# A change to a kernel

A Trainium2 kernel in raw Bass. Each change is traced through the code before it is run; then its result is given, and at the end why.

## The inputs

From the reference program:

~~~python
kernel_name = 'mk_prb_d2_jaxref_r8_9c1601'
~~~

The reference program's inputs, by name, type and shape:

~~~text
L0_attn_hidden_states: float32 [2, 1024, 256]
L0_attn_q_w: float32 [256, 256]
L0_attn_q_b: float32 [256]
L0_attn_k_w: float32 [256, 256]
L0_attn_k_b: float32 [256]
L0_attn_v_w: float32 [256, 256]
L0_attn_v_b: float32 [256]
L0_attn_o_w: float32 [256, 256]
L0_attn_o_b: float32 [256]
L0_ffn_W_up: float32 [1024, 256]
L0_ffn_W_gate: float32 [1024, 256]
L0_ffn_W_down: float32 [256, 1024]
L1_attn_q_w: float32 [256, 256]
L1_attn_k_w: float32 [256, 256]
L1_attn_v_w: float32 [256, 256]
L1_attn_q_b: float32 [256]
L1_attn_k_b: float32 [256]
L1_attn_v_b: float32 [256]
L1_attn_out_w: float32 [256, 256]
L1_attn_out_b: float32 [256]
L1_ffn_SU_ug: float32 [256]
L1_ffn_SU_dp: float32 [1024]
L1_ffn_Wscale_ug: float32 [2048]
L1_ffn_Wscale_dp: float32 [256]
L1_ffn_W_up: float32 [1024, 256]
L1_ffn_W_gate: float32 [1024, 256]
L1_ffn_W_down: float32 [256, 1024]
~~~

## The kernel

This version passes the check below. Parts that the changes do not touch are left out, as marked.

~~~python
from contextlib import ExitStack
from itertools import chain, islice
import concourse.bass as bass
from concourse import mybir
F32 = mybir.dt.float32
F32R = mybir.dt.float32r
ALU = mybir.AluOpType
ACT = mybir.ActivationFunctionType
AX = mybir.AxisListType
NT = 2048
NCH = 4
KB = 1024
NP, LAG = 16, 2
EARLY, MOST = 106, 3
PROJECT = (56, 112, 120)
FIRST = 12
RATE0 = 0.8
COST = {"v": 0.7, "ln_turn": 1.0, **{n + a: 0.7 for n in ("gate", "up", "down") for a in ("", "_a")}}
APART = 2.06
COLS = dict(qb0=(0, 2), qb1=(2, 2), kb1=(4, 2), vb1=(6, 2), suu=(8, 2), sud=(10, 8), wsu=(18, 8), wsg=(26, 8), eps5=(34, 1))
NCOL = 35
SEMAPHORES = """
init lns lnv lnd lnr lnn lnb lnh lnl bx fold w0h w0l sus
ta ts tc tl tp tt suh sgd
kvp kvz kvv kvm kve kvk kvo kvs
qp qn qr qe qg
an ard arr aa av ah al ao xa x0 x1
g u t v1 ue h hh hl d
# ... lines 29 to 35 stand in the diff
oe0 oe1 num0 num1 rc0 rc1 rs0 rs1 late0 late1 late2 late3 wl y
""".split()
class Ring:
    def __init__(self, slots):
        self.slots, self.i = list(slots), -1
    def next(self):
        self.i = (self.i + 1) % len(self.slots)
        return self.slots[self.i]
    def pair(self):
        if self.i % 2 == 0:
            self.next()
        b = self.next()
        self.next()
        return b
def work_order():
    order = []
    def put(*piece):
        order.append(piece)
    ps, pf = Ring([0, 1]), Ring([3, 4, 5])
    def layernorm(n, ring):
        put("ln_stats", n)
        yield
        put("ln_norm", n)
        yield
        put("ln_turn", n, ring.next(), ring.next())
        yield
    def weave(main, side, rate):
        due = 0.0
        for _ in main:
            due += rate
            while due >= 1:
                due -= 1
                next(side, None)
    def ternary(n):
        put("tern_abs", n)
        yield
        yield
        put("tern_scale", n, ps.next())
        yield
        put("tern_cut", n, 0)
        yield
        put("tern_cut", n, 1)
# ... lines 78 to 172 left out
    def side0():
        bf = 0
        for n, _ in enumerate(attention0()):
# ... lines 176 to 205 left out
    def main(layer):
        norm = iter(())
        for c in range(NCH):
            for k, _ in enumerate(ffn(layer, c)):
# ... lines 210 to 254 left out
    def half_tile(ring):
        k = next(halves, None)
# ... lines 257 to 273 left out
    def rows(p, ring):
# ... lines 275 to 277 left out
        done.add(p)
# ... lines 279 to 281 left out
    for k, _ in enumerate(main(1)):
# ... lines 283 to 304 left out
                tile(ps)
                tile(ps)
                apart -= APART
            seen = len(order)
    put("load_exp")
    put("load_wl")
    st, mxr = Ring([0, 1, 2, 3]), Ring([4, 5, 6])
    plan = {}
    def later(s, *piece):
        plan.setdefault(s, []).append(piece)
    projecting = {s + i for s in PROJECT for i in range(8)}
    halves = iter(range(2 * next(tiles), 32 * NP))
    if EARLY // 16 - 1 not in done:
        ready.append((1, EARLY // 16 - 1))
    s, loaded, kept = 0, 2, 0
    while s < 8 * NP + LAG or any(k >= s for k in plan):
        live = s < 8 * NP
        for piece in plan.get(s, []):
            if piece[0] == "recip":
                p = piece[1]
                put(*piece)
                if p == NP - 2:
                    later(s + 1, "join")
                elif p % 4 == 3:
                    g = p // 4
                    later(s + 6, "times", g)
                    later(s + 9, "high", g)
                    later(s + 11, "low", g)
                    for i in range(8):
                        later(PROJECT[g] + i, "project", g, i // 2, i % 2)
            elif piece[0] in ("times", "high", "low", "join"):
                put(*piece)
        if live:
            put("scores", s, 0, st.pair())
            for _ in range(kept):
                half_tile(mxr)
        for piece in plan.get(s, []):
            if piece[0] == "project":
                if piece[3] == 0:
                    held = mxr.next()
                put(*piece, held)
        if 0 <= s - LAG < 8 * NP:
# ... lines 347 to 353 stand in the diff
                later(s + (6 if p < NP - 2 else 1), "recip", p)
        if live:
            put("scores", s, 1, st.pair())
            free = MOST if s not in projecting else 0
            if ready and ready[0][0] <= s:
                rows(ready.pop(0)[1], mxr)
                free -= 1
            kept = min(free, 1)
            for _ in range(free - kept):
                half_tile(mxr)
        if loaded < NP and s >= 8 * (loaded - 1) - 1 and loaded in done:
            put("load_s", loaded)
            loaded += 1
        s += 1
    return order
def program(nc, x_d, wa0, tern, wa1, wo1, wf1, cols_d, bkv_d, cos_d, sin_d, had_d, mask_d, ident_d, pad_d, sel_d, wl_d, ob_d, wsd_d, y_d):
    with ExitStack() as ctx:
        base = -(-nc.sbuf_base // 32) * 32
        def sb(name, kb, shape, dt=F32):
            return nc.alloc_sbuf_tensor_at(name, shape, dt, offset=base + int(kb * KB))
        q = {n: ctx.enter_context(nc.semaphore(f"s_{n}")) for n in SEMAPHORES}
        d = {n: ctx.enter_context(nc.semaphore(f"d_{n}")) for n in DMAS}
        X = sb("X", 0, [128, 16, 256])
        COS = sb("COS", 16, [128, 1024])
        SIN = sb("SIN", 20, [128, 1024])
        cols = sb("cols", 24, [128, NCOL])
        s16 = sb("s16", 24.25, [128, 16])
        HAD = sb("HAD", 24.5, [128, 128])
        HADN = sb("HADN", 25, [128, 128])
        IDN = sb("IDN", 25.5, [128, 128])
        MASK = sb("MASK", 26, [128, 128])
        ONES = sb("ONES", 27, [128, 128])
        mx = [sb(f"mx{i}", 27.5 + i / 8, [128, 2, 8, 2]) for i in range(2)]
        mxc = [sb(f"mxc{i}", 27.8125 + i / 16, [128, 16]) for i in range(2)]
        s16b = sb("s16b", 27.75, [128, 8])
        VBB = sb("VBB", 206, [128, 2, 128])
        mrow = [sb(f"mrow{i}", 206 + i / 2, [16, 128], F32R) for i in range(2)]
        XH = sb("XH", 28, [128, 2, NT], F32R)
        XL = sb("XL", 44, [128, 2, NT], F32R)
        W0H = sb("W0H", 60, [128, 2, 1024], F32R)
        W0L = sb("W0L", 68, [128, 2, 1024], F32R)
        W1H = sb("W1H", 60, [128, 2, 768], F32R)
        W1L = sb("W1L", 66, [128, 2, 768], F32R)
        WOH = sb("WOH", 80, [128, 2, 256], F32R)
        WOL = sb("WOL", 82, [128, 2, 256], F32R)
# ... lines 399 to 404 left out
        ve = [sb(f"ve{i}", 132 + 1.25 * i, [128, 2, 129]) for i in range(4)]
        kvb = [sb(f"kvb{i}", 137 + i * 0.5625, [128, 136]) for i in range(2)]
        zs = [sb(f"zs{i}", 139 + 2 * i, [128, 512]) for i in range(2)]
        at = [sb(f"at{i}", 143 + i, [128, 256]) for i in range(4)]
        AH = sb("AH", 147, [128, 2, 512], F32R)
        AL = sb("AL", 151, [128, 2, 512], F32R)
        BKV = sb("BKV", 204, [128, 512])
        UGH = sb("UGH", 108, [128, 2, 2048], F32R)
        UGL = sb("UGL", 124, [128, 2, 2048], F32R)
        DH = sb("DH", 140, [128, 8, 256], F32R)
        DL = sb("DL", 148, [128, 8, 256], F32R)
        hh = [sb(f"hh{i}", (156, 158, 160, 76)[i], [128, 512], F32R) for i in range(4)]
        hl = [sb(f"hl{i}", (162, 164, 166, 78)[i], [128, 512], F32R) for i in range(4)]
        us = [sb(f"us{i}", (156, 158, 160, 76)[i], [128, 512]) for i in range(4)]
        sg = [sb(f"sg{i}", 168 + 2 * i, [128, 512]) for i in range(3)]
        stg = [sb(f"stg{i}", 174 + 8 * i, [128, 2048]) for i in range(2)]
        XC = [sb(f"XC{i}", (190, 194, 156, 160)[i], [128, 4, 256]) for i in range(4)]
        XD = [sb(f"XD{i}", (16, 20, 198)[i], [128, 4, 256]) for i in range(3)]
        stg2 = sb("stg2", 190, [128, 2048])
        OB = sb("OB", 202, [128, 256])
        WSD = sb("WSD", 203, [128, 256])
        rz = [sb(f"rz{i}", 207 + i / 8, [128, 2, 8]) for i in range(2)]
        bst = [sb(f"bst{i}", 207.25 + i / 8, [128, 4, 6]) for i in range(2)]
        mv = [sb(f"mv{i}", 207.5 + i / 32, [128, 4, 2]) for i in range(2)]
        rstd = [sb(f"rstd{i}", 207.5625 + i / 32, [128, 4]) for i in range(2)]
        rots = [[sb(f"rot{b}{i}", (190, 84)[b] + 2 * i, [128, 512]) for i in range(4)] for b in range(2)]
        spls = [[sb(f"spl{b}{i}", (174, 92)[b] + 2 * i, [128, 512], F32R) for i in range(4)] for b in range(2)]
        VV = sb("VV", 174, [128, 16 * 272 + 16])
        KM = [sb(f"KM{i}", (100, 104)[i], [128, 1024], F32R) for i in range(2)]
        QM = [sb(f"QM{i}", (72, 192)[i], [128, 1024], F32R) for i in range(2)]
        KS = [sb(f"KS{i}", (196, 84)[i], [128, 1024], F32R) for i in range(2)]
        QS = [sb(f"QS{i}", (200, 60)[i], [128, 1024], F32R) for i in range(2)]
        P = [sb(f"P{i}", 108 + 8 * i, [128, 2048]) for i in range(4)]
        OE = [sb(f"OE{i}", 140 + 2 * i, [128, 512]) for i in range(2)]
        NUM = [sb(f"NUM{i}", 28 + 4 * i, [128, 1024]) for i in range(2)]
        DEN = [sb(f"DEN{i}", 36 + 4 * i, [128, 1024]) for i in range(2)]
        OH = [sb(f"OH{i}", 44 + 4 * i, [128, 1024], F32R) for i in range(2)]
        OL = [sb(f"OL{i}", 52 + 4 * i, [128, 1024], F32R) for i in range(2)]
        SEL = sb("SEL", 146, [128, 128])
        WLR = sb("WLR", 144, [128, 2, 256])
        WLH = sb("WLH", 76, [128, 2, 256], F32R)
# ... lines 446 to 451 stand in the diff
        scr_q, scr_k = (nc.dram_tensor(n, (16, 64, NT), F32).ap() for n in ("scr_q", "scr_k"))
        scr_o = nc.dram_tensor("scr_o", (16, 4, 32, 512), F32).ap()
        scr_r = nc.dram_tensor("scr_r", (16, 4, 512), F32).ap()
        TERN = (TU, TG, TD)
        su, sgt, sdn, sgd, suh = (s16[:, i:i + 1] for i in (3, 4, 5, 6, 7))
        def col(name, i=0):
            a = COLS[name][0] + i
            return cols[:, a:a + 1]
        def r32(ap):
            return ap.bitcast(F32)
        def chunk(c):
            return slice(c * 512, (c + 1) * 512)
        def flat(t):
            return t[:, :, :].rearrange("p k n -> p (k n)")
        def ln_buffer(n):
            return XC[n] if n < 4 else XD[min(n - 4, 2)]
        def half_chunk(c, m):
            return X[:, 4 * c + 2 * m:4 * c + 2 * m + 2, :].rearrange("p t d -> p (t d)")
        def over_tiles(row, n):
            return row[:, :].rearrange("p (o d) -> p o d", o=1).broadcast_to([128, n, 256])
        def v_head(tt, h):
            return VV[:, 272 * tt + 17 * h:272 * tt + 17 * h + 32]
        def heads(p):
            b, j = divmod(p, 8)
            return slice(2 * j, 2 * j + 2), slice(b * 1024, (b + 1) * 1024)
        def slot_value(p):
            return 16 * (p // 2 + 1)
        STAGE = {"wa0": (0, 16), "tern0": (1, 16), "tern1": (0, 32), "tern2": (1, 32), "down": (0, 48), "wa1": (1, 64),
                 "up": (0, 64), "gate": (1, 80)}
        def o_slots(p):
            if p == NP - 2:
                return ("late0", 16), ("late1", 64), ("late2", 16), ("late3", 16)
            o, g = p % 2, p // 4
            i = g % 2
            n = 16 * (p // 2 + 1)
            done = 64 * (4 * (g // 2) + p % 4 + 1)
            return (f"oe{o}", n), (f"num{i}", done), (f"rc{o}", n), (f"rs{o}", n)
        order = work_order()
        block = ctx.enter_context(nc.Block())
        def way_out(e, p):
            (s_o, n_o), (s_n, _), (s_r, _), _ = o_slots(p)
            i, o = p // 4 % 2, p % 2
            e.dma_start(scr_o[p].rearrange("c k n -> (c k) n"), OE[o][:, :]).then_inc(d[s_o], 16)
# ... lines 495 to 499 left out
            if p > 7:
                e.wait_ge(q["gl"], p // 4 - 1)
# ... lines 502 to 505 left out
        def recip_out(e, p):
# ... lines 507 to 511 left out
            for h in range(2):
                row = 32 * (p % 4) + 16 * h
                e.dma_start(DEN[i][row:row + 16, :].rearrange("r (a n) -> r a n", a=2),
                            scr_r[p, 2 * h:2 * h + 2, :].rearrange("(o a) n -> o a n", o=1).broadcast_to([16, 2, 512])).then_inc(d[s_n], 16)
        @block.sync
        def _(e):
# ... lines 518 to 533 left out
            def load_down():
# ... lines 535 to 537 left out
                e.dma_start(scr_q[:, 48:64, :], pad_d[0:1].broadcast_to([16, 16, NT])).then_inc(d["pad"], 16)
                e.dma_start(scr_k[:, 48:64, :], pad_d[1:2].broadcast_to([16, 16, NT])).then_inc(d["pad"], 16)
# ... lines 540 to 564 left out
            def load_m(p):
# ... lines 566 to 575 left out
                hs, ts = heads(p)
                e.dma_start(r32(QM[p % 2][:, :]), scr_q[hs, :, ts]).then_inc(d[f"qm{p % 2}"], 16)
                e.dma_start(r32(KM[p % 2][:, :]), scr_k[hs, :, ts]).then_inc(d[f"km{p % 2}"], 16)
            def max_rows(p, b):
                hs, ts = heads(p)
                e.wait_ge(q["ma"], p + 1)
                e.dma_start(scr_q[hs, 48, ts].rearrange("h (q n) -> h q n", n=128), r32(mrow[p % 2][:, :])).then_inc(d[f"m{p % 2}"], 16)
            def load_s(p):
# ... lines 584 to 594 left out
                hs, ts = heads(p)
                e.dma_start(r32(QS[p % 2][:, :]), scr_q[hs, :, ts]).then_inc(d[f"qs{p % 2}"], 16)
                e.dma_start(r32(KS[p % 2][:, :]), scr_k[hs, :, ts]).then_inc(d[f"ks{p % 2}"], 16)
            def load_wl():
                e.wait_ge(q["d"], 64)
                e.dma_start(SEL[:, :], sel_d).then_inc(d["wl"], 16)
                e.dma_start(WLR[:, :, :], wl_d).then_inc(d["wl"], 16)
# ... lines 602 to 612 left out
            def last(banks):
                for i in range(2):
                    for cc in range(2):
                        ts = slice(8 + 4 * cc + 2 * i, 10 + 4 * cc + 2 * i)
                        e.wait_ge(q["ly"], 2 * i + cc + 1)
                        e.dma_start(y_d[:, ts, :], X[:, ts, :]).then_inc(d["y"], 16)
            parts = {f.__name__: f for f in (start, load_wa0, load_ob1, tern_abs, load_down, load_cs, load_wa1, load_up, load_gate, qk_split, load_m, load_s, max_rows,
                                             load_wl, out, recip, project, last)}
# ... lines 621 to 625 left out
        def _(e):
            freed = {}
            def claim(b):
                if b in freed:
                    e.wait_ge(*freed[b])
            def claim_pair(b):
                claim(b)
                if freed.get(b + 1) != freed.get(b):
                    claim(b + 1)
            def sums(out, pairs, start=True, stop=True):
                for j, (l, r) in enumerate(pairs):
                    i = e.matmul(out, l, r, start=start and j == 0, stop=stop and j == len(pairs) - 1)
                return i
            def two_tiles(out, r, pairs, first, last):
                for j, (l, x) in enumerate(pairs):
                    i = e.matmul(out[:, r * 256:r * 256 + 256], l, x, start=first and r == 0 and j == 0, stop=last and j == len(pairs) - 1,
                                 skip_group_check=True)
                return i
            def three(wh, wl, xh, xl):
                return [(wh, xh), (wh, xl), (wl, xh)]
            def wide(w_h, w_l, m0, c):
                ms = slice(m0, m0 + 128)
# ... lines 648 to 653 left out
            def ln_turn(n, *banks):
                for b in banks:
                    claim(b)
# ... lines 657 to 659 left out
                for k, b in enumerate(banks):
                    for t in range(4):
                        i = e.transpose(bank[b][:, t * 128:(t + 1) * 128], ln_buffer(n)[:, t, k * 128:(k + 1) * 128], IDN[:, :])
                    i.then_inc(q["lnb"], 1)
                    freed[b] = q["lnl"], 2 * n + k + 1
            def tern_scale(n, b):
                claim(b)
# ... lines 667 to 669 left out
                e.matmul(bank[b][:, 0:1], ONES[:, :], s16[:, n:n + 1], start=True, stop=True).then_inc(q["ts"], 1)
                freed[b] = q["tc"], n + 1
            def kv_in(tt, b):
                tk = slice(tt * 128, (tt + 1) * 128)
                claim(b)
# ... lines 675 to 693 left out
            def q0(c, m, b):
                ms = slice(m * 128, (m + 1) * 128)
                claim(b)
# ... lines 697 to 699 left out
            def att_n(tt, b):
                ts = slice(tt * 128, (tt + 1) * 128)
                claim(b)
                e.wait_ge(q["kvs"], tt // 8 + 1)
                e.wait_ge(q["qg"], 2 * (tt // 4) + 2)
                for g in range(2):
                    i = e.matmul(bank[b][:, g * 136:(g + 1) * 136], QP[:, g, ts], kvb[g][:, :], start=True, stop=True)
                i.then_inc(q["an"], 1)
                freed[b] = q["aa"], tt + 1
            def att_t(c, m, b):
                h = 2 * c + m
                claim(b)
                e.wait_ge(q["aa"], 2 * h + 2)
                for k in range(2):
                    for t in range(2):
                        i = e.transpose(bank[b][:, k * 256 + t * 128:k * 256 + (t + 1) * 128], at[(2 * h + t) % 4][:, k * 128:(k + 1) * 128], IDN[:, :])
                i.then_inc(q["av"], 1)
                freed[b] = q["al"], h + 1
            def att_b(c, m, b):
                claim(b)
                e.wait_ge(q["al"], 2 * c + m + 1)
                for t in (2 * m, 2 * m + 1):
                    ts = slice(t * 128, (t + 1) * 128)
                    i = sums(bank[b][:, t % 2 * 256:t % 2 * 256 + 256],
                             [x for k in range(2) for x in ((AH[:, k, ts], W0H[:, k, 768:1024]), (AH[:, k, ts], W0L[:, k, 768:1024]),
                                                            (AL[:, k, ts], W0H[:, k, 768:1024]))])
                i.then_inc(q["ao"], 1)
                freed[b] = q["xa"], 2 * c + m + 1
            def add_vb(b):
                claim(b)
# ... lines 730 to 734 left out
            def prep_down(n, b):
                claim(b)
# ... lines 737 to 739 left out
            def prep_ug(u, b):
# ... lines 741 to 743 left out
                hs = slice(h * 512, (h + 1) * 512)
                claim(b)
# ... lines 746 to 751 left out
            def down(layer, c, m, first=False):
# ... lines 753 to 764 left out
                for t in range(4) if layer == 0 else range(2) if first else range(2, 4):
                    ts = slice(t * 128, (t + 1) * 128)
                    pairs = [(hh[i][:, ts], TD[:, m, :]), (hl[i][:, ts], TD[:, m, :])] if layer == 0 else \
                        [(hh[i][:, ts], DH[:, m, :]), (hh[i][:, ts], DL[:, m, :]), (hl[i][:, ts], DH[:, m, :])]
                    o = two_tiles(bank[6 + t // 2], t % 2, pairs, m == 0, m == 7)
                if not first:
                    o.then_inc(q["d"], 1)
            def gate_a(layer, c, m, b):
                claim(b)
# ... lines 774 to 778 left out
            def gate(layer, c, m, b):
                f = 32 * layer + 8 * c + m
                if layer == 0:
                    claim(b)
# ... lines 783 to 791 left out
            def up_a(layer, c, m, b):
                claim(b)
                sums(bank[b], wide(UGH, UGL, m * 128, c)[:3], stop=False)
            def up(layer, c, m, b):
                f = 32 * layer + 8 * c + m
                if layer == 0:
                    claim(b)
# ... lines 799 to 805 left out
            def qk(c, n, b0, b1):
                i = 2 * c + n
                for m, b in enumerate((b0, b1)):
                    claim(b)
# ... lines 810 to 815 left out
            def v(tt, b):
                tk = slice(tt * 128, (tt + 1) * 128)
                claim(b)
# ... lines 819 to 823 left out
            def max_tile(p, u, b):
# ... lines 825 to 829 left out
                for h in range(2):
                    hr = slice(64 * h, 64 * h + 64)
                    e.matmul(bank[b + h], QM[p % 2][hr, qt * 128:(qt + 1) * 128], KM[p % 2][hr, chunk(half)], start=True, stop=True).then_inc(q["mt"], 1)
                freed[b] = freed[b + 1] = q["mx"], 32 * p + 2 * u + 2
            def max_half(p, u, h, b):
# ... lines 835 to 838 left out
                claim(b)
                hr = slice(64 * h, 64 * h + 64)
                e.matmul(bank[b], QM[p % 2][hr, qt * 128:(qt + 1) * 128], KM[p % 2][hr, chunk(half)], start=True, stop=True).then_inc(q["mt"], 1)
                freed[b] = q["mx"], 32 * p + 2 * u + h + 1
            def max_rows(p, b):
                claim(b)
                e.wait_ge(q["mc"], p + 1)
                e.transpose(bank[b][0:16, 0:128], mxc[p % 2][:, :], IDN[:, :]).then_inc(q["mr"], 1)
                freed[b] = q["ma"], p + 1
            def scores(s, half, b):
                p, kt = divmod(s, 8)
                claim_pair(b)
                if half == 0 and kt == 0:
                    e.wait_ge(d[f"ks{p % 2}"], slot_value(p))
                    e.wait_ge(d[f"qs{p % 2}"], slot_value(p))
                for h in range(2):
                    hr = slice(64 * h, 64 * h + 64)
                    i = e.matmul(bank[b + h], KS[p % 2][hr, kt * 128:(kt + 1) * 128], QS[p % 2][hr, chunk(half)], start=True, stop=True)
                i.then_inc(q["sc"], 1)
                freed[b] = freed[b + 1] = q["ex"], 2 * s + half + 1
            def values(s):
                p, kt = divmod(s, 8)
                b, j = divmod(p, 8)
                e.wait_ge(q["ex"], 2 * s + 2)
                if s == 0:
                    e.wait_ge(q["vv"], 16)
                    e.wait_ge(q["x1"], 8)
                if kt == 0 and p > 0:
                    e.wait_ge(q["oe"], p)
                for c in range(4):
                    i = e.matmul(PS[32 * c:32 * c + 32, 7, :], v_head(8 * b + kt, 2 * j + c // 2), P[s % 4][:, chunk(c // 2 + 2 * (c % 2))],
                                 start=(kt == 0), stop=(kt == 7), tile_position=(0, 32 * c))
                i.then_inc(q["pv"], 1)
            def project(g, n, r, b):
                i, f = g % 2, g % 2
                ts = slice((2 * n + r) * 128, (2 * n + r + 1) * 128)
                if r == 0:
                    claim(b)
                    e.wait_ge(q["gl"], g + 1)
                o = two_tiles(bank[b], r, ((OH[i][:, ts], WOH[:, f, :]), (OH[i][:, ts], WOL[:, f, :]), (OL[i][:, ts], WOH[:, f, :])), True, True)
                if r == 1:
                    o.then_inc(q["pj"], 1)
# ... lines 881 to 898 stand in the diff
                    for cc in range(2):
                        for r in range(2):
                            ts = slice((2 * i + r) * 128, (2 * i + r + 1) * 128)
                            o = two_tiles(bank[acc[2 * cc + i]], r, ((LH[:, ts], WLH[:, cc, :]), (LH[:, ts], WLL[:, cc, :]), (LL[:, ts], WLH[:, cc, :])), False, True)
                        o.then_inc(q["lp"], 1)
            parts = {f.__name__: f for f in (start, ln_turn, tern_scale, kv_in, kv_out, q0, att_n, att_t, att_b, add_vb, prep_down, prep_ug,
                                             gate_a, gate, up_a, up, down_a, down, ffn_end, qk, v, max_half, max_rows, scores, values, project, last)}
            parts["max"] = max_tile
            for name, *args in order:
                if name in parts:
                    parts[name](*args)
        @block.vector
        def _(e):
            newest = {}
            def x_ready(c, m):
                if (c, m) in newest:
                    e.wait_ge(*newest[c, m])
            def start():
                e.memset(ONES[:, :], 1.0).then_inc(q["init"], 1)
                for i in range(4):
                    e.memset(ve[i][:, :, 128:129], 1.0).then_inc(q["init"], 1)
            def ln_stats(n):
                c, i = n % 4, n % 2
                if n < 4:
                    e.wait_ge(d[f"x{c}"], 16)
                else:
                    for m in range(2):
                        x_ready(c, m)
                if n >= 2:
                    e.wait_ge(q["lnv"], n - 1)
                    e.wait_ge(q["lnn"], n - 1)
                for t in range(4):
                    o = e.bn_stats(bst[i][:, t, :], X[:, 4 * c + t, :])
                o.then_inc(q["lns"], 1)
                e.wait_ge(q["lns"], n + 1)
                for t in range(4):
                    o = e.bn_aggr(mv[i][:, t, :], bst[i][:, t, :])
                o.then_inc(q["lnv"], 1)
            def ln_norm(n):
                c, i = n % 4, n % 2
                e.wait_ge(q["lnd"], n + 1)
                e.reciprocal(rstd[i][:, :], rstd[i][:, :]).then_inc(q["lnr"], 1)
# ... lines 941 to 943 left out
                for t in range(4):
                    o = e.tensor_scalar(ln_buffer(n)[:, t, :], X[:, 4 * c + t, :], mv[i][:, t, 0:1], rstd[i][:, t:t + 1], ALU.subtract, ALU.mult)
                o.then_inc(q["lnn"], 1)
            def ln_turn(n, *banks):
                for k, b in enumerate(banks):
# ... lines 949 to 957 left out
            def signs():
# ... lines 959 to 961 left out
                e.tensor_scalar(s16[:, 8:10], cols[:, a:a + 2], 1.0 / 16, None, ALU.mult).then_inc(q["sus"], 1)
                e.tensor_scalar(s16b[:, :], cols[:, z:z + 8], 1.0 / 32, None, ALU.mult).then_inc(q["sus"], 1)
                e.tensor_scalar(HADN[:, :], HAD[:, :], -1.0, None, ALU.mult).then_inc(q["sus"], 1)
            def tern_scale(n, b):
                i, _ = STAGE[f"tern{n}"]
                sc, hi, lo = (s16[:, j + n:j + n + 1] for j in (3, 10, 13))
                e.wait_ge(q["ts"], n + 1)
                e.tensor_scalar(sc, bank[b][:, 0:1], 1.0 / 262144, 1e-8, ALU.mult, ALU.add).then_inc(q["tc"], 1)
                e.wait_ge(q["tc"], n + 1)
                e.tensor_scalar(hi, sc, 0.5, None, ALU.mult)
                e.tensor_scalar(lo, sc, -0.5, None, ALU.mult).then_inc(q["tl"], 1)
                e.wait_ge(q["tl"], n + 1)
                e.tensor_scalar(flat(TERN[n]), stg[i][:, :], lo, None, ALU.is_lt).then_inc(q["tp"], 1)
            def tern_cut(n, j):
                i, _ = STAGE[f"tern{n}"]
                hi = s16[:, 10 + n:11 + n]
                js = slice(j * 1024, (j + 1) * 1024)
# ... lines 979 to 981 left out
            def add_vb(b):
                for k in range(2):
                    e.tensor_scalar(VBB[:, k, :], ONES[:, :], col("vb1", k), None, ALU.mult).then_inc(q["vbb"], 1)
                e.wait_ge(d["ob"], 32)
                e.wait_ge(q["vbm"], 1)
                e.tensor_tensor(OB[:, :], bank[b][:, 0:256], OB[:, :], ALU.add).then_inc(q["ob"], 1)
            def half():
                e.tensor_scalar(suh, su, 0.5, None, ALU.mult).then_inc(q["suh"], 1)
            def scales():
                e.tensor_tensor(sgd, sgt, sdn, ALU.mult).then_inc(q["sgd"], 1)
                e.wait_ge(q["sgd"], 1)
                e.tensor_tensor(sgd, sgd, su, ALU.mult).then_inc(q["sgd"], 1)
                e.wait_ge(q["sgd"], 2)
                e.tensor_scalar(sgd, sgd, 0.5, None, ALU.mult).then_inc(q["sgd"], 1)
            def kv_in(tt, b):
# ... lines 997 to 1000 left out
                e.tensor_tensor(zk[j][:, :], bank[b][:, 0:256], BKV[:, 0:256], ALU.add).then_inc(q["kvz"], 1)
                e.tensor_tensor(ve[j][:, :, 0:128], bank[b][:, 256:512].rearrange("p (g n) -> p g n", g=2),
                                BKV[:, 256:512].rearrange("p (g n) -> p g n", g=2), ALU.add).then_inc(q["kvv"], 1)
            def kv_sums(b):
# ... lines 1005 to 1007 left out
                for g in range(2):
                    e.tensor_tensor(kvb[g][:, 0:128], bank[2][:, g * 129:g * 129 + 128], MASK[:, :], ALU.mult)
                    i = e.tensor_scalar(kvb[g][:, 128:136], MASK[:, 0:128:16], bank[2][:, g * 129 + 128:g * 129 + 129], None, ALU.mult)
                i.then_inc(q["kvs"], 1)
            def q0(c, m, b):
# ... lines 1013 to 1016 left out
                e.tensor_scalar(zs[m][:, :], bank[b], col("qb0", m), 0.0, ALU.add, ALU.min).then_inc(q["qn"], 1)
                e.tensor_scalar(QP[:, m, chunk(c)], bank[b], col("qb0", m), 0.0, ALU.add, ALU.max).then_inc(q["qr"], 1)
            def kv_sum(tt):
                j = tt % 4
                e.wait_ge(q["kve"], tt + 1)
                e.scalar_tensor_tensor(zk[j][:, :], zk[j][:, :], 0.0, ek[j][:, :], ALU.max, ALU.add).then_inc(q["kvk"], 1)
            def att_n(tt, b):
# ... lines 1024 to 1026 left out
                e.tensor_scalar(rz[i][:, :, :], nd[:, :, 128:136], 1e-6, None, ALU.add).then_inc(q["ard"], 1)
                e.wait_ge(q["ard"], tt + 1)
                e.reciprocal(rz[i][:, :, :], rz[i][:, :, :]).then_inc(q["arr"], 1)
# ... lines 1030 to 1032 left out
                e.tensor_tensor(at[tt % 4][:, :].rearrange("p (g h o) -> p g h o", g=2, h=8), nd[:, :, 0:128].rearrange("p g (h o) -> p g h o", h=8),
                                rz[i][:, :, :].rearrange("p g (h o) -> p g h o", o=1).broadcast_to([128, 2, 8, 16]), ALU.mult).then_inc(q["aa"], 1)
            def att_t(c, m, b):
                h = 2 * c + m
                ms = slice(m * 256, m * 256 + 256)
                e.wait_ge(q["ah"], h + 1)
                e.tensor_tensor(AL[:, :, ms], bank[b].rearrange("p (k n) -> p k n", k=2), r32(AH[:, :, ms]), ALU.subtract).then_inc(q["al"], 1)
            def att_b(c, m, b):
                e.wait_ge(q["ao"], 2 * c + m + 1)
                x_ready(c, m)
                e.tensor_tensor(half_chunk(c, m), bank[b], half_chunk(c, m), ALU.add).then_inc(q["xa"], 1)
                newest[c, m] = q["xa"], 2 * c + m + 1
            def gate(layer, c, m, b):
                f = 32 * layer + 8 * c + m
                s = sg[f % 3]
                if layer == 0:
                    e.wait_ge(q["t"], f + 1)
                    e.scalar_tensor_tensor(s[:, :], s[:, :], 1.0, bank[b], ALU.add, ALU.mult).then_inc(q["v1"], 1)
            def up(layer, c, m, b):
# ... lines 1052 to 1057 left out
                e.tensor_tensor(s[:, :], s[:, :], bank[b], ALU.mult).then_inc(q["h"], 1)
            def ffn_end(layer, c):
# ... lines 1060 to 1062 left out
                for m in range(2):
                    x_ready(c, m)
                    xs = half_chunk(c, m)
                    if layer == 0:
                        e.scalar_tensor_tensor(xs, bank[6 + m], sgd, xs, ALU.mult, ALU.add).then_inc(q["x0"], 1)
                    else:
                        e.tensor_tensor(xs, bank[6 + m], xs, ALU.add).then_inc(q["x1"], 1)
                    newest[c, m] = q["x1" if layer else "x0"], 2 * c + m + 1
            def prep_down(n, b):
                e.wait_ge(q["dh"], 2 * n + 2)
                for r in range(2):
                    cc = 2 * n + r
                    e.scalar_tensor_tensor(DL[:, cc, :], bank[b][:, r * 256:(r + 1) * 256], s16b[:, cc:cc + 1], r32(DH[:, cc, :]),
                                           ALU.mult, ALU.subtract).then_inc(q["dl"], 1)
            def prep_ug(u, b):
                n, k, h = u // 4, u // 2 % 2, u % 2
                ds = slice(n * 1024 + h * 512, n * 1024 + (h + 1) * 512)
                e.wait_ge(q["uh"], u + 1)
                e.scalar_tensor_tensor(UGL[:, k, ds], bank[b], s16[:, 8 + k:9 + k], r32(UGH[:, k, ds]), ALU.mult, ALU.subtract).then_inc(q["ul"], 1)
            def qk(c, n, *banks):
# ... lines 1083 to 1091 left out
                for m, b in enumerate(banks):
# ... lines 1093 to 1095 left out
                    e.scalar_tensor_tensor(rot[m][:, :], bank[b], col(name, m), COS[:, cs], ALU.add, ALU.mult)
                    if i and m == 0:
                        e.wait_ge(q["rg"], 2 * i)
                    e.scalar_tensor_tensor(rot[2 + m][:, :], bank[b], col(name, m), SIN[:, cs], ALU.add, ALU.mult).then_inc(q["rs"], 1)
            def qk_split(c, n):
# ... lines 1101 to 1103 left out
                for m in range(2):
                    e.wait_ge(q["sh"], 2 * i + m + 1)
                    if i:
                        e.wait_ge(d[f"sp{2 * m + 1}"], 16 * i)
                    e.scalar_tensor_tensor(spl[2 * m + 1][:, :], rot[m][:, :], sc, r32(spl[2 * m][:, :]), ALU.mult, ALU.subtract).then_inc(q["sl"], 1)
            def max_tile(p, u, b):
                e.wait_ge(q["mt"], 32 * p + 2 * u + 2)
                if u == 0 and p > 1:
                    e.wait_ge(q["mc"], p - 1)
                qt, half = divmod(u, 2)
                e.tensor_reduce(mx[p % 2][:, :, qt, half], PS[:, b:b + 2, :], AX.X, ALU.max).then_inc(q["mx"], 2)
            def max_half(p, u, h, b):
                if u == 0 and h == 0 and p > 1:
                    e.wait_ge(q["mc"], p - 1)
                qt, half = divmod(u, 2)
                e.wait_ge(q["mt"], 32 * p + 2 * u + h + 1)
                e.tensor_reduce(mx[p % 2][:, h, qt, half:half + 1], bank[b], AX.X, ALU.max).then_inc(q["mx"], 1)
            def max_join(p):
                e.wait_ge(q["mx"], 32 * (p + 1))
                if p > 1:
                    e.wait_ge(q["mr"], p - 1)
                e.tensor_reduce(mxc[p % 2][:, :], mx[p % 2][:, :, :, :].rearrange("p h q a -> p (h q) a"), AX.X, ALU.max).then_inc(q["mc"], 1)
            def recip(p):
                _, _, (s_r, n_r), _ = o_slots(p)
                e.wait_ge(d[s_r], n_r)
                e.reciprocal(RC[p % 2][:, :], RC[p % 2][:, :]).then_inc(q["rcp"], 1)
            def join():
                e.wait_ge(d["num1"], o_slots(13)[1][1])
                e.wait_ge(d["late1"], 64)
                e.wait_ge(q["fill"], 2)
                e.tensor_tensor(NUM[1][:, :], NUM[1][:, :], DEN[1][:, :], ALU.mult).then_inc(q["gm"], 1)
                e.wait_ge(q["gm"], 4)
                e.wait_ge(q["pj"], 8)
                e.tensor_copy(OH[1][:, :], NUM[1][:, :]).then_inc(q["gh"], 1)
                e.wait_ge(q["gh"], 4)
                e.tensor_tensor(OL[1][:, :], NUM[1][:, :], r32(OH[1][:, :]), ALU.subtract).then_inc(q["gl"], 1)
            def project(g, n, r, b):
                if r == 0:
                    return
                bt, f = divmod(g, 2)
                xs = half_chunk(2 * bt + n // 2, n % 2)
                e.wait_ge(q["pj"], 4 * g + n + 1)
                if f:
                    e.wait_ge(q["pjx"], 4 * (g - 1) + n + 1)
# ... lines 1148 to 1167 stand in the diff
            for name, *args in order:
                if name in parts:
                    parts[name](*args)
        @block.scalar
        def _(e):
            def start():
                e.dma_start(cols[:, :], cols_d).then_inc(d["cols"], 16)
                for t, src in ((IDN, ident_d), (MASK, mask_d), (HAD, had_d), (BKV, bkv_d)):
                    e.dma_start(t[:, :], src).then_inc(d["c"], 16)
            def ln_stats(n):
                i = n % 2
                e.wait_ge(q["lnv"], n + 1)
                if n == 0:
                    e.wait_ge(d["cols"], 16)
                if n >= 2:
                    e.wait_ge(q["lnn"], n - 1)
                e.activation(rstd[i][:, :], mv[i][:, :, 1], ACT.Sqrt, bias=col("eps5")).then_inc(q["lnd"], 1)
            def ln_turn(n, *banks):
                for k, b in enumerate(banks):
                    e.wait_ge(q["lnb"], 2 * n + k + 1)
                    e.activation(XH[:, k, chunk(n % 4)], bank[b], ACT.Copy).then_inc(q["lnh"], 1)
            def w0h():
                e.wait_ge(d["st0"], 16)
                e.activation(W0H[:, :, :], stg[0][:, :].rearrange("p (k n) -> p k n", k=2), ACT.Copy).then_inc(q["w0h"], 1)
            def tern_abs(n):
                i, value = STAGE[f"tern{n}"]
                e.wait_ge(d[f"st{i}"], value)
                e.activation(flat(TERN[n]), stg[i][:, :], ACT.Abs, accum_out=s16[:, n:n + 1]).then_inc(q["ta"], 1)
            def kv_in(tt, b):
                j = tt % 4
                e.wait_ge(q["kvm"], tt + 1)
                e.activation(ek[j][:, :], ek[j][:, :], ACT.Exp).then_inc(q["kve"], 1)
            def q0(c, m, b):
                e.wait_ge(q["qn"], 2 * c + m + 1)
                e.activation(zs[m][:, :], zs[m][:, :], ACT.Exp).then_inc(q["qe"], 1)
            def att_t(c, m, b):
                h = 2 * c + m
                e.wait_ge(q["av"], h + 1)
                if h >= 2:
                    e.wait_ge(q["ao"], h - 1)
                e.activation(AH[:, :, m * 256:m * 256 + 256], bank[b].rearrange("p (k n) -> p k n", k=2), ACT.Copy).then_inc(q["ah"], 1)
            def prep_attn1():
                e.wait_ge(d["st1"], STAGE["wa1"][1])
                e.wait_ge(q["ao"], 8)
                for o, n, H in ((0, 768, W1H), (1536, 256, WOH)):
                    raw = stg[1][:, o:o + 2 * n].rearrange("p (k n) -> p k n", k=2)
                    e.activation(H[:, :, :], raw, ACT.Copy).then_inc(q["w1h"], 1)
            def prep_down(n, b):
                e.wait_ge(q["pd"], n + 1)
                for r in range(2):
                    cc = 2 * n + r
                    e.activation(DH[:, cc, :], bank[b][:, r * 256:(r + 1) * 256], ACT.Copy, scale=s16b[:, cc:cc + 1]).then_inc(q["dh"], 1)
            def prep_ug(u, b):
                n, k, h = u // 4, u // 2 % 2, u % 2
                ds = slice(n * 1024 + h * 512, n * 1024 + (h + 1) * 512)
# ... lines 1223 to 1275 left out
            def out(p):
# ... lines 1277 to 1280 left out
                e.activation(OE[p % 2][:, :], bank[7], ACT.Copy).then_inc(q["oe"], 1)
            def load_exp():
                e.activation(rz[0][:, 0, 0:1], ONES[:, 0:1], ACT.Exp)
            def last(banks):
                halves = [slice(0, 256), slice(256, 512)]
# ... lines 1286 to 1288 left out
                for qs in halves:
                    e.activation(OE[1][:, qs], PS[:, 7, qs], ACT.Copy).then_inc(q["lo"], 1)
                for i, qs in enumerate(halves):
                    e.wait_ge(q["ln"], i + 1)
                    e.activation(LH[:, qs], OE[0][:, qs], ACT.Copy).then_inc(q["lh"], 1)
            parts = {f.__name__: f for f in (start, ln_stats, ln_turn, w0h, tern_abs, kv_in, q0, att_t, prep_attn1, prep_down, prep_ug, gate, up,
                                             hidden, qk_split, v, max_rows, scores, out, load_exp, last)}
# ... lines 1296 to 1299 left out
        def _(e):
            def bias(layer, c):
                xs = X[:, 4 * c:4 * c + 4, :]
# ... lines 1303 to 1307 left out
                e.tensor_tensor(xs, xs, over_tiles(OB, 4), ALU.add).then_inc(q["bx"], 1)
            def fold():
# ... lines 1310 to 1312 left out
                e.tensor_tensor(raw, raw, over_tiles(WSD, 8), ALU.mult).then_inc(q["fold"], 1)
# ... lines 1314 to 1319 left out
            def q0(c, m, b):
# ... lines 1321 to 1323 left out
                e.tensor_tensor(QP[:, m, chunk(c)], zs[m][:, :], QP[:, m, chunk(c)], ALU.add).then_inc(q["qg"], 1)
            def butterfly(k):
# ... lines 1326 to 1331 left out
                e.tensor_tensor(z[:, :, k % 2, :], a[:, :, 0, :], a[:, :, 1, :], ALU.subtract if k % 2 else ALU.add).then_inc(q["bf"], 1)
            def prep_attn1():
                for i, (o, n, H, L) in enumerate(((0, 768, W1H, W1L), (1536, 256, WOH, WOL))):
# ... lines 1335 to 1340 left out
            def up(layer, c, m, b):
# ... lines 1342 to 1344 left out
                else:
                    s = sg[f % 3]
                    e.wait_ge(q["ue"], f - 31)
                    e.tensor_tensor(s[:, :], s[:, :], us[f % 4][:, :], ALU.mult).then_inc(q["h"], 1)
# ... lines 1349 to 1358 left out
            def qk(c, n, *banks):
# ... lines 1360 to 1365 left out
                e.tensor_tensor(rot[1][:, :], rot[1][:, :], rot[2][:, :], ALU.add).then_inc(q["rg"], 1)
            def load_wl():
                e.wait_ge(d["wl"], 32)
                e.tensor_copy(WLH[:, :, :], WLR[:, :, :]).then_inc(q["wl"], 1)
                e.wait_ge(q["wl"], 1)
                e.tensor_tensor(WLL[:, :, :], WLR[:, :, :], r32(WLH[:, :, :]), ALU.subtract).then_inc(q["wl"], 1)
# ... lines 1372 to 1379 left out
            def times(g):
# ... lines 1381 to 1383 left out
                e.tensor_tensor(NUM[i][:, :], NUM[i][:, :], DEN[i][:, :], ALU.mult).then_inc(q["gm"], 1)
            def high(g):
# ... lines 1386 to 1389 left out
                e.tensor_copy(OH[i][:, :], NUM[i][:, :]).then_inc(q["gh"], 1)
            def low(g):
                i = g % 2
                e.wait_ge(q["gh"], g + 1)
                e.tensor_tensor(OL[i][:, :], NUM[i][:, :], r32(OH[i][:, :]), ALU.subtract).then_inc(q["gl"], 1)
                if g == 2:
                    e.wait_ge(q["gl"], 3)
# ... lines 1397 to 1410 left out
def kernel(**inp):
# ... lines 1412 to 1437 left out
    def rows(a):
        return np.broadcast_to(a[None, :], (128, 256))
    ob = np.ascontiguousarray(np.stack([rows(inp["L0_attn_o_b"]), rows(inp["L1_attn_out_b"])]))
    wsd = np.ascontiguousarray(rows(inp["L1_ffn_Wscale_dp"]))
    bkv = np.ascontiguousarray(np.broadcast_to(np.concatenate([inp["L0_attn_k_b"], inp["L0_attn_v_b"]])[None, :], (128, 512)))
# ... lines 1443 to 1449 left out
    wl = np.zeros((128, 2, 256), np.float32)
# ... lines 1451 to 1453 left out
    for c in range(4):
        h, half = divmod(c, 2)
        wl[32 * c:32 * c + 16, half] = wo[96 + 16 * h:112 + 16 * h, 1]
    arrays["sel"], arrays["wl"] = sel, wl
# ... lines 1458 to 1473 left out
~~~

## The check

Each version is built for the chip and then run in the instruction-level simulator with its race detector on. The run must end, and the outputs must be finite and agree with the reference within bounds. A version can fail by a data race, a semaphore race, a deadlock, NaN or inf, wrong values, a read of memory that it has not written, or a refusal by the build. The simulator fills memory that was never written with NaN and refuses most reads of bytes that still belong to an earlier tile. The race detector takes semaphore waits and drains, with what follows from them, as order. Queue order serves between TensorE's matmuls and transposes, except in the row-tile case below; on another engine it does not order a compute instruction's write after an earlier compute instruction's read, whatever the distance. It also counts as data races, when nothing orders them, two engines on one PSUM bank and 32-partition quadrant, reads included; two matmuls from different row tiles of one tiling mode into one bank and quadrant; and two Pool instructions in which different Q7 cores both read or both write the same 16 partitions, the cores being counted from each operand's start partition. A wait on an engine's compute instruction covers its earlier compute instructions. Most reads of SBUF or PSUM bytes last written under another tensor's name are refused, padding included.

## Change 1, to the kernel above

~~~diff
--- before.py
+++ after.py
@@ -29,7 +29,7 @@
 w1h w1l vbb vbm ob bf pd dh dl pu uh ul
 qk rs rg sh sl vp vv vones
 mt mx mc mr ma sc ex pv oe rcp gm gh gl pj pjx wl fill
-lo lden lr ln lh ll lp ly
+lo lden lr lb ln lh ll lp ly
 """.split()
 DMAS = """
 cols c ob wsd x0 x1 x2 x3 st0 st1 cs pad sp0 sp1 sp2 sp3 km0 km1 qm0 qm1 ks0 ks1 qs0 qs1 m0 m1
@@ -347,7 +347,7 @@
             t = s - LAG
             put("values", t)
             if t == 8 * NP - 1:
-                put("last", list(range(6)))
+                put("last", [1, 2, 3, 4, 5, 6, 0])
             elif t % 8 == 7:
                 p = t // 8
                 put("out", p)
@@ -446,6 +446,8 @@
         WLL = sb("WLL", 78, [128, 2, 256], F32R)
         LH = sb("LH", 152, [128, 512], F32R)
         LL = sb("LL", 154, [128, 512], F32R)
+        RB = sb("RB", 156, [128, 512])
+        RL = sb("RL", 158, [128, 16])
         RC = [sb(f"RC{i}", 150 + i / 8, [128, 16]) for i in range(2)]
         PS = ctx.enter_context(nc.psum_tensor("PS", [128, 8, 512], F32))
         bank = [PS[:, i, :] for i in range(8)]
@@ -881,18 +883,33 @@
                     freed[b] = q["pjx"], 4 * g + n + 1
             def last(banks):
                 halves = [slice(0, 256), slice(256, 512)]
-                den, acc = banks[:2], banks[2:]
-                e.wait_ge(d["wl"], 32)
-                for i, qs in enumerate(halves):
-                    claim(den[i])
-                    e.wait_ge(q["lo"], i + 1)
-                    e.matmul(bank[den[i]][:, 0:256], SEL[:, :], OE[1][:, qs], start=True, stop=True).then_inc(q["lden"], 1)
-                e.wait_ge(q["gl"], 4)
-                for n, b in enumerate(acc):
-                    claim(b)
+                den, *wide_den = banks[:3]
+                acc = banks[3:]
+                def others(n):
+                    claim(acc[n])
                     for r in range(2):
                         ts = slice((2 * n + r) * 128, (2 * n + r + 1) * 128)
-                        two_tiles(bank[b], r, ((OH[1][:, ts], WOH[:, 1, :]), (OH[1][:, ts], WOL[:, 1, :]), (OL[1][:, ts], WOH[:, 1, :])), True, False)
+                        two_tiles(bank[acc[n]], r, ((OH[1][:, ts], WOH[:, 1, :]), (OH[1][:, ts], WOL[:, 1, :]), (OL[1][:, ts], WOH[:, 1, :])), True, False)
+                e.wait_ge(q["gl"], 4)
+                others(0)
+                claim(den)
+                e.wait_ge(d["wl"], 32)
+                for t in range(4):
+                    if t % 2 == 0:
+                        e.wait_ge(q["lo"], t // 2 + 1)
+                    o = e.matmul(bank[den][:, 4 * t:4 * t + 4], OE[1][:, t * 128:(t + 1) * 128], SEL[:, 0:128:32], start=True, stop=True)
+                o.then_inc(q["lden"], 1)
+                others(1)
+                for b in wide_den:
+                    claim(b)
+                e.wait_ge(q["lr"], 2)
+                for t in range(4):
+                    ts = slice(t * 128, (t + 1) * 128)
+                    o = e.matmul(bank[wide_den[t // 2]][:, ts], RB[:, ts], IDN[:, :], start=True, stop=True)
+                    if t % 2 == 1:
+                        o.then_inc(q["lb"], 1)
+                others(2)
+                others(3)
                 e.wait_ge(q["wl"], 2)
                 for i, qs in enumerate(halves):
                     e.wait_ge(q["ll"], i + 1)
@@ -1148,20 +1165,24 @@
                 e.tensor_tensor(xs, bank[b], xs, ALU.add).then_inc(q["pjx"], 1)
             def last(banks):
                 halves = [slice(0, 256), slice(256, 512)]
+                den, *wide_den = banks[:3]
+                acc = banks[3:]
+                e.wait_ge(q["lden"], 1)
+                e.reciprocal(RL[:, :], bank[den][:, 0:16]).then_inc(q["lr"], 1)
+                e.wait_ge(q["lr"], 1)
+                e.tensor_copy(RB[:, :].rearrange("p (c o) -> p c o", o=32), RL[:, :].rearrange("p (c o) -> p c o", o=1).broadcast_to([128, 16, 32])).then_inc(q["lr"], 1)
+                e.wait_ge(d["late0"], 16)
                 for i, qs in enumerate(halves):
-                    e.wait_ge(q["lden"], i + 1)
-                    if i == 0:
-                        e.wait_ge(d["late0"], 16)
-                    e.reciprocal(OE[0][:, qs], bank[banks[i]][:, 0:256]).then_inc(q["lr"], 1)
-                    e.wait_ge(q["lr"], i + 1)
-                    e.tensor_tensor(OE[0][:, qs], OE[1][:, qs], OE[0][:, qs], ALU.mult).then_inc(q["ln"], 1)
+                    e.wait_ge(q["lb"], i + 1)
+                    e.tensor_tensor(OE[0][:, qs], bank[wide_den[i]][:, qs], OE[1][:, qs], ALU.mult).then_inc(q["ln"], 1)
+                for i, qs in enumerate(halves):
                     e.wait_ge(q["lh"], i + 1)
                     e.tensor_tensor(LL[:, qs], OE[0][:, qs], r32(LH[:, qs]), ALU.subtract).then_inc(q["ll"], 1)
                 for i in range(2):
                     for cc in range(2):
                         xs = half_chunk(2 + cc, i)
                         e.wait_ge(q["lp"], 2 * i + cc + 1)
-                        e.tensor_tensor(xs, bank[banks[2 + 2 * cc + i]], xs, ALU.add).then_inc(q["ly"], 1)
+                        e.tensor_tensor(xs, bank[acc[2 * cc + i]], xs, ALU.add).then_inc(q["ly"], 1)
             parts = {f.__name__: f for f in (start, ln_stats, ln_norm, ln_turn, bias, w0l, signs, tern_scale, tern_cut, add_vb, half, scales, kv_in, kv_sums, q0,
                                              kv_sum, att_n, att_t, att_b, gate, up, ffn_end, prep_down, prep_ug, qk, qk_split, max_half, max_join, recip, join, project, last)}
             parts["max"] = max_tile
~~~

### Trace

**Step 1, the diff in order.**
- Semaphore list: adds `lb`.
- Work order: `last` gets `[1, 2, 3, 4, 5, 6, 0]` in place of banks 0 to 5.
- SBUF: adds `RB` at 156 KiB (2 KiB) and `RL` at 158 KiB (64 B).
- PE `last`: den = bank 1, wide_den = banks 2 and 3, acc = banks 4, 5, 6, 0. The denominators become four matmuls with N=4, `lden` is incremented once, four identity matmuls increment `lb` twice, and the `others` groups are interleaved.
- DVE `last`: `RL` reciprocal, `RB` broadcast copy (`lr` 1, 2), multiply from PSUM into `OE[0]`, then the `LL` subtractions in a second loop, then final adds from `acc`.

**Step 2, unpacking and semaphores.** Both engines write `den, *wide_den = banks[:3]` and `acc = banks[3:]`, so acc has 4 entries and index `2*cc+i` runs 0..3. Printed compute semaphores come to about 102 and DMA ones to roughly 40, below the 256 on the core, of which some are reserved. `lb` is not a duplicate in the printed lists.

**Step 3, are the denominators the same numbers?** The old form gave out[m, n] = sum over k of SEL[k, m]·OE1[k, n]. The new one has `OE[1][:, t*128:(t+1)*128]` stationary (K=128, M=128) and `SEL[:, 0:128:32]` moving (columns 0, 32, 64, 96). It gives D[token p, c] at bank 1 column 4t+c.
- t=0 fills columns 0..3, t=3 fills 12..15. Each has `start=True`. The Trainium skill's PSUM page says that this clears written bits, not data, so earlier columns survive. `bank[den][:, 0:16]` is fully written.
- The lines that fill `sel` are left out. The old code took a reciprocal of all 128 rows and fed the product to a full-K matmul, so no column could be zero. With four 32-row chunks c as in `wl[32 * c:32 * c + 16, half]`, column 32c stands for its block. The head's denominator sits at row 32c+16, the seventeenth column of `v_head`, the same for every row of the chunk.

**Step 4, the way back.** `RL[p, 4t+c]` = 1/D. The copy views RB as c=16, o=32, so RB[p, 32(4t+c)+o] = RB[p, 128t + 32c + o]. Shapes are [128,16,32] on both sides. The matmul with `RB[:, ts]` and IDN gives out[m, n] = RB[n, 128t+m], which for m = 32c+o is 1/D of token 128t+n, chunk c. That is the layout that `OE[1]` needs.
- t=0,1 write bank 2 columns 0:256; t=2,3 write bank 3 columns 256:512. DVE reads `bank[wide_den[i]][:, qs]`: bank 2 at 0:256, bank 3 at 256:512. Every read column is written. No index is off by a half.
- Zero times a finite reciprocal stays zero. All operands are fp32, so the numbers stay close to the old ones.

**Step 5, PE/DVE handshake on real values.** PE waits `gl >= 4`, does `others(0)` on bank 4, waits wl DMA 32, `lo` 1, then t=0,1, `lo` 2, t=2,3, with `lden` to 1. DVE waits `lden` 1, reciprocal takes `lr` to 1, waits 1, copy takes it to 2. PE, after `others(1)`, waits `lr` 2, and t=1 gives `lb` 1, t=3 gives `lb` 2. DVE multiplies after each. Could either side wait in a ring? `gl` 4 comes from `join`: out(14) falls at s=121, recip at 122, join at 123, while `last` is at 129. So DVE reaches it before its own `last`. The join's wait `pj >= 8` needs projects 0 and 1, whose last slots are s=63 and 119. The chain moves forward.

**Step 6, the split loops.** DVE now issues both `ln` before waiting for `lh` 1. Scalar first does both `lo` copies, then waits `ln` 1, `lh` 1, `ln` 2, `lh` 2. Nothing in Scalar's printed loop needs `ll`. PE's `ll` 1 arrives later but arrives. Three lines of Scalar's `last` before the copies are left out; they are unchanged.

**Step 7, bank conflicts.** While DVE reads bank 1, PE works on bank 5, then waits `lr` 2, which covers the reciprocal. While DVE reads bank 2 after `lb` 1, PE writes bank 3, then 6 and 0. Scalar's bank 7 is touched by none of them. During the final adds PE writes another acc bank: `lp` n covers only finished banks, and each acc bank receives its last matmul before its `lp`. These are different banks, so this question produces nothing.

**Step 8, is bank 6 free, and the others?** `last` had not used bank 6 before. `mxr` is Ring([4, 5, 6]); project 2 takes four consecutive turns in s=120..127 unless a half tile intervenes, and each user sets `freed`: `pjx`, `mx` or `ma`. `others(2)` begins with `claim(acc[n])`, a wait on that. Banks 0..3 are freed by `ex` up to 256, and `claim(den)` and `claim(b)` cover 1, 2, 3, with `others(3)` claiming 0. The former set 0..5 is contained in the new one, so no `pjx` ordering for the X tiles is lost: `lp` 1 comes after all four `others`. The X add is therefore still behind project 2's add on the same DVE.

**Step 9, accumulation groups.** `others(n)` starts only at r=0, j=0; r=1 overwrites on clear bits. The final `two_tiles(..., False, True)` adds. No intervening `start` hits banks 4, 5, 6 or 0: the den and identity matmuls are in 1, 2, 3. The interleaving is harmless.

**Step 10, the space under RB and RL.** 156 to 158.06 KiB holds `hh0`, `us0`, `XC2`, `hh1`, `us1`. LL ends at 156. Printed tensors live at the tail (P to 140, OE to 144, WLR, SEL, RC, LH, LL) do not reach it. Placement of the tensors in the left-out lines 399 to 404 is not shown. Layer 1's `us` and `hh` are used before `x1` reaches 8; `values(0)` waits `e.wait_ge(q["x1"], 8)` on PE, and PE's own `down` reads precede. DVE writes RL after `lden`, hence after all of that. RB and RL are fully written under their own names before being read; RL's read is closed by `e.wait_ge(q["lr"], 1)`.

**Step 11, OE[0] and OE[1].** The multiply writes OE[0] after `e.wait_ge(d["late0"], 16)`, the DMA that read it for p=14. It reads OE[1], ordered by PE's `lo` 2 through `lden`. Scalar's LH copy waits `ln`; LL's read of OE[0] follows `lh`, which follows `ln`. The new write is not earlier than permitted.

**Step 12, legality.** Each `tensor_tensor` has at most one PSUM input. The reciprocal reads PSUM and writes SBUF. Matmuls use fp32 with K=128, M=128, N=4 or 128, inside one bank. IDN at 25.5 KiB lies outside XD's 16..24 and is still used by `max_rows`.

**Step 13, weighing.** No fault was found. The riskiest new access is the RB write over former `hh`/`us` bytes, closed by `e.wait_ge(q["lden"], 1)`; next is bank 6, closed by `claim(acc[n])`. The remaining doubt is the unseen `sel` content and the left-out allocations. The forecast is a pass.

Verdict before the run: it passes the check (chance of passing: 90 in 100).

### Result

The version passed the check. It also gave the right result on a Trainium2 chip.

## Why change 1 passed

A near version failed with a data race:

~~~text
PsumBankConflict: PSUM bank conflict (core 0): DVE READ(PS) and the earlier PE WRITE(PS) both use PSUM bank 2, partitions 0-31, and nothing orders them: the earlier instruction is PE instruction #3549 and engine DVE is only synchronized with PE instructions through #3547.
Prior Instruction I-5451 :  PE Matmult out=[dt.float32@PS_set+1408:[[4096, 128], [1, 128]]] in=[dt.float32@IDN_56_set:[[128, 128], [1, 128]], dt.float32@RB_186_set+384:[[512, 128], [1, 128]]] start_tensor_calc=True stop_tensor_calc=True tile_size=(128, 128) tile_position=(0, 0)  update:S[s_lb]++1
[cut]
~~~

From that version to this one:

~~~diff
--- before.py
+++ after.py
@@ -348,5 +348,5 @@
             put("values", t)
             if t == 8 * NP - 1:
-                put("last", [1, 2, 4, 5, 6, 0])
+                put("last", [1, 2, 3, 4, 5, 6, 0])
             elif t % 8 == 7:
                 p = t // 8
@@ -884,5 +884,6 @@
             def last(banks):
                 halves = [slice(0, 256), slice(256, 512)]
-                den, wide_den, *acc = banks
+                den, *wide_den = banks[:3]
+                acc = banks[3:]
                 def others(n):
                     claim(acc[n])
@@ -900,9 +901,10 @@
                 o.then_inc(q["lden"], 1)
                 others(1)
-                claim(wide_den)
+                for b in wide_den:
+                    claim(b)
                 e.wait_ge(q["lr"], 2)
                 for t in range(4):
                     ts = slice(t * 128, (t + 1) * 128)
-                    o = e.matmul(bank[wide_den][:, ts], RB[:, ts], IDN[:, :], start=True, stop=True)
+                    o = e.matmul(bank[wide_den[t // 2]][:, ts], RB[:, ts], IDN[:, :], start=True, stop=True)
                     if t % 2 == 1:
                         o.then_inc(q["lb"], 1)
@@ -1164,5 +1166,6 @@
             def last(banks):
                 halves = [slice(0, 256), slice(256, 512)]
-                den, wide_den, *acc = banks
+                den, *wide_den = banks[:3]
+                acc = banks[3:]
                 e.wait_ge(q["lden"], 1)
                 e.reciprocal(RL[:, :], bank[den][:, 0:16]).then_inc(q["lr"], 1)
@@ -1172,5 +1175,5 @@
                 for i, qs in enumerate(halves):
                     e.wait_ge(q["lb"], i + 1)
-                    e.tensor_tensor(OE[0][:, qs], bank[wide_den][:, qs], OE[1][:, qs], ALU.mult).then_inc(q["ln"], 1)
+                    e.tensor_tensor(OE[0][:, qs], bank[wide_den[i]][:, qs], OE[1][:, qs], ALU.mult).then_inc(q["ln"], 1)
                 for i, qs in enumerate(halves):
                     e.wait_ge(q["lh"], i + 1)
~~~

The place most easily broken is the return of the reciprocals. DVE multiplies the first half once `lb` is 1, while PE goes on with t=2 and t=3, waiting for nothing between.

This version keeps the engines apart with `bank[wide_den[t // 2]][:, ts]` on PE and `bank[wide_den[i]][:, qs]` on DVE. With `[1, 2, 3, 4, 5, 6, 0]`, t=0,1 fill bank 2 and t=2,3 fill bank 3. DVE reads bank 2 after `lb` 1 and bank 3 after `lb` 2.

The near version used `bank[wide_den]` for all four, which is bank 2. Its message fits t=3: PS offset 1408 is 2·512+384, the weights are RB+384, and the update is `s_lb`. DVE was ordered only through #3547, so by the count of four matmuls #3547 is t=1 and #3549 is t=3. The DVE read is likely the i=0 multiply, behind `e.wait_ge(q["lb"], i + 1)`; the message does not print that instruction.

The columns differ (0:256 read, 384:512 written), so no byte is shared. The deciding rule, in the check's text and on the Trainium skill's PSUM page, goes by bank and 32-partition quadrant.

The trace in hindsight. The forecast was right. Step 7 decided it, with step 4's bank map: "While DVE reads bank 2 after `lb` 1, PE writes bank 3" is the protection that the near version lacks. Step 13 ranked RB's reused bytes as the riskiest access and did not name this one.

Step 2's "about 102" recounts to 101 printed compute semaphores; 40 printed DMA ones is right.

Step 3 rested on the left-out `sel` fill, step 6 on three left-out Scalar lines, and step 10 on the left-out allocations. The pass and the right chip result settle these doubts for this version.

To carry over. When one engine starts reading a PSUM result after a partial semaphore count while PE still writes the rest, check that the remaining matmuls go to another bank (or quadrant); disjoint columns of one bank do not suffice.
